# A change to a kernel

A Trainium2 kernel in raw Bass. Each change is traced through the code before it is run; then its result is given, and at the end why.

## The inputs

From the reference program:

~~~python
kernel_name = 'mk_flamingo_gated_d2_seqx_r4_2a418d'
~~~

The reference program's inputs, by name, type and shape:

~~~text
x: float32 [8, 100, 256]
ctx_768: float32 [8, 361, 192]
mask_BxS2_bk0: bool [8, 361]
g_xattn: float32 [2]
g_ffn: float32 [2]
L0_xattn_Wq: float32 [256, 512]
L0_xattn_Wk: float32 [192, 512]
L0_xattn_Wv: float32 [192, 512]
L0_xattn_Wo: float32 [512, 256]
L0_xattn_bo: float32 [256]
L0_ffn_wf: float32 [256, 256]
L0_ffn_uf: float32 [256, 256]
L0_ffn_bf: float32 [256]
L0_ffn_wi: float32 [256, 256]
L0_ffn_ui: float32 [256, 256]
L0_ffn_bi: float32 [256]
L0_ffn_wc: float32 [256, 256]
L0_ffn_uc: float32 [256, 256]
L0_ffn_bc: float32 [256]
L0_ffn_wo: float32 [256, 256]
L0_ffn_uo: float32 [256, 256]
L0_ffn_bo: float32 [256]
L0_ffn_in_c: float32 [256]
L1_xattn_ln_x_g: float32 [192]
L1_xattn_ln_x_b: float32 [192]
L1_xattn_ln_l_g: float32 [256]
L1_xattn_ln_l_b: float32 [256]
L1_xattn_qn_g: float32 [64]
L1_xattn_kn_g: float32 [64]
L1_xattn_Wq: float32 [256, 256]
L1_xattn_Wkv: float32 [512, 192]
L1_xattn_Wlkv: float32 [512, 256]
L1_xattn_Wo: float32 [256, 256]
L1_xattn_bo: float32 [256]
L1_ffn_router_w: float32 [32, 256]
L1_ffn_router_bias: float32 [32]
L1_ffn_gate_w: float32 [32, 128, 256]
L1_ffn_up_w: float32 [32, 128, 256]
L1_ffn_down_w: float32 [32, 256, 128]
L1_ffn_sgate_w: float32 [512, 256]
L1_ffn_sup_w: float32 [512, 256]
L1_ffn_sdown_w: float32 [256, 512]
~~~

## The kernel

This version passes the check below. Parts that the changes do not touch are left out, as marked.

~~~python
import concourse.bass as bass
from concourse import mybir
from contextlib import ExitStack
NB = 8
S = 100
D = 256
KD = D // 128
C = 192
CR = C - 128
L = 361
LT = 3
LP = LT * 128
LR = L - 2 * 128
H0 = 8
H1 = 4
DH = 64
I0 = H0 * DH
I1 = H1 * DH
NK1 = LP + S
NE = 32
NSH = 4
TOK = NB * S
HALF = TOK // 2
BIG = 1e30
class Jobs:
    def __init__(self, banks, seq):
        self.banks = banks
        self.at, self.kind, self.count, self.high = {}, {}, {}, {}
# ... lines 29 to 31 left out
        for n, (key, kind) in enumerate(seq):
# ... lines 33 to 40 left out
    def bank(self, key):
        return self.banks[self.at[key] % len(self.banks)]
    def done(self, key):
        return self.at[key] + 1
    def emptied(self, key):
        return self.count[key]
# ... lines 47 to 49 left out
def build(nc, x, ctx, ctx_t, mask, rows, gate_rows, cols, w0, wo0, wffn, wlat, wctx, wo1, wrt, wmoe, ident_in, sel_in, out):
    F = mybir.dt.float32
    R = mybir.dt.float32r
    BF = mybir.dt.bfloat16
# ... lines 54 to 56 left out
    LE = L + 1
    with ExitStack() as stack, ExitStack() as early, ExitStack() as mid, ExitStack() as late:
        def sb(name, shape, dt=F, where=stack):
            return where.enter_context(nc.sbuf_tensor(name, shape, dt))
        def sem(name):
# ... lines 62 to 73 stand in the diff
        unit = sb("unit", [128, 1])
        nhalf = sb("nhalf", [128, 16])
        X = sb("X", [S, NB, D])
        xnfull = sb("XN", [128, NB * D])
        XN = xnfull[0:S, :].rearrange("p (b n) -> p b n", b=NB)
        WH = sb("WH", [128, 8 * KD * D], R)
        WL = sb("WL", [128, 8 * KD * D], R)
        Wrt = sb("Wrt", [128, KD, NE])
        P = sb("P", [S, 3, 512])
        PTs = sb("PTs", [128, 2, 4 * S])
        osb = sb("osb", [S, 2, I0])
        oTh = sb("oTh", [128, 2, 4, S], R)
        oTl = sb("oTl", [128, 2, 4, S], R)
        bn = sb("bn", [S, 6])
        bnc = sb("bnc", [128, LT, 6])
        MV = sb("MV", [128, 4, NB, 2])
        RS = sb("RS", [128, 4, NB])
# ... lines 91 to 100 left out
        bob = sb("bob", [S, 3, D])
        lmax = sb("lmax", [S, NB])
        lsum = sb("lsum", [S, NB])
        lrec = sb("lrec", [S, NB])
        def halves(t, lo, hi, k):
            return t[:, lo:hi].rearrange("p (k n) -> p k n", k=k)
        WF = [t[:, :].rearrange("p (g k n) -> p g k n", g=8, k=KD) for t in (WH, WL)]
# ... lines 108 to 128 stand in the diff
        v1flat = V1[:, :, :, :].rearrange("p b t n -> p (b t n)")
        ctok = xnfull[:, 0:2 * LT * C].rearrange("p (s t n) -> p s t n", s=2, t=LT)
        cval = xnfull[:, 2 * LT * C:2 * LT * C + 2 * LP].rearrange("p (k n) -> p k n", k=2)
        cells = [sb(n, [128, KD, S], R, mid) for n in ("cellH", "cellL")]
        mask8 = sb("mask8", [1, NB, L], mybir.dt.uint8, mid)
# ... lines 134 to 144 left out
        after = mid
# ... lines 146 to 165 left out
        w3f = take(v1flat, NB * 3 * NE, S).rearrange("p (b i n) -> p b i n", b=NB, i=3)
        w3b = take(v1flat, NB * 3 * NE // 2, S).bitcast(BF).rearrange("p (b n) -> p b n", b=NB)
        wT3 = take(v1flat, TOK // 2, 96).bitcast(BF)
# ... lines 169 to 181 stand in the diff
                 "st1", "rs1", "xn1", "j2", "e2a", "e2v", "h2",
                 "gated", "sigd", "tand", "celld", "cell_hi", "cell_lo",
                 "cst", "crs", "cnd", "cvald", "cnh", "cnl", "ksqd", "kss", "knd", "wctx_split", "lat_hi", "lat_lo",
                 "st2", "rs2", "z2d", "zh", "zl", "j3", "e3a", "e3v", "h3", "qss", "qknd",
                 "st3", "rs3", "y4", "j4", "e4v", "lsub", "lexp", "w3r",
# ... lines 187 to 210 stand in the diff
            if t + 1 < NB:
                seq += [(("ct", t + 1, i), "dve") for i in range(LT)]
            if t > 0:
                seq += [(("kt", t - 1, i), "dve") for i in range(LT)]
        J2 = Jobs([bank[0], bank[1], bank[6], bank[7]], seq)
# ... lines 216 to 218 left out
        seq = []
# ... lines 220 to 225 left out
        HEADS0 = NB * H0
        SBANK = [bank[2], bank[3], bank[6]]
        block = stack.enter_context(nc.Block())
        @block.sync
        def _(sp):
# ... lines 231 to 263 stand in the diff
                load_ck(b)
            sp.wait_ge(j2, len(J2.left))
            sp.wait_ge(cell_lo, NB + 1)
            sp.dma_start(rawlat[:, 0:6 * D].rearrange("p (k n) -> p k n", k=KD), wlat.rearrange("(k p) n -> p k n", p=128)).then_inc(ld_lat, 16)
            sp.dma_start(rawlat[:, 6 * D:8 * D].rearrange("p (k n) -> p k n", k=KD), wo1.rearrange("(k p) n -> p k n", p=128)).then_inc(ld_lat, 16)
            sp.wait_ge(pvd, HEADS0 + NB * H1)
# ... lines 270 to 284 left out
        def _(pool):
            chain = [0]
            def own(ins):
                chain[0] += 1
                ins.then_inc(plink, 1)
                pool.wait_ge(plink, chain[0])
            def split(dst, src, done):
                own(pool.tensor_copy(dst[0], src))
# ... lines 293 to 349 stand in the diff
                power(rstdc[:, s, :], mvc[:, s, :, 1], LT).then_inc(crs, 1)
# ... lines 351 to 403 left out
        def _(pe):
            def empty(jobs, key, ev):
                before = jobs.before(key)
                if before:
                    pe.wait_ge(ev[before[0]], before[1])
            def emptied(jobs, key, ev):
                eng, n = jobs.emptied(key)
                pe.wait_ge(ev[eng], n)
# ... lines 412 to 414 left out
            def product(dst, w, v, start, stop, skip=False):
                pe.matmul(dst, w[0], v[0], start=start, stop=False, skip_group_check=skip)
                pe.matmul(dst, w[0], v[1], start=False, stop=False, skip_group_check=skip)
                return pe.matmul(dst, w[1], v[0], start=False, stop=stop, skip_group_check=skip)
# ... lines 419 to 438 left out
            def values(g, h, bt, vals, rows_):
# ... lines 440 to 447 left out
            def heads(n, g0, sc, pv, tiles):
                for h in range(n):
                    turn(g0 + h, tiles)
                    if h + 3 < n:
                        sc(h + 3)
                    if h:
                        pv(h - 1)
                pv(n - 1)
            def turn_rows(jobs, key, sem_out, src, n):
# ... lines 457 to 547 stand in the diff
                for i in range(LT):
                    key = ("ct", b, i)
# ... lines 550 to 552 left out
                    m.then_inc(j2, 1)
# ... lines 554 to 587 left out
            def gates_c(t):
                pe.wait_ge(cell_hi, t + 1)
                for low in range(2):
                    if low:
                        pe.wait_ge(cell_lo, t + 1)
                    for g in range(3):
                        for m in range(KD):
                            for k in range(KD):
# ... lines 596 to 599 left out
                                else:
                                    for half in w:
                                        pe.matmul(gate_out(t, g, m), half, cells[0][:, k, :], start=False, stop=False,
# ... lines 603 to 610 stand in the diff
                gates_c(t)
# ... lines 612 to 619 left out
            pe.wait_ge(e2v, J2.total["dve"])
# ... lines 621 to 627 stand in the diff
                    key = ("hx", b)
                    empty(J3, key, E3)
                    dst = J3.bank(key)[0:S, 0:D]
# ... lines 631 to 646 left out
                def sc(h):
                    o = 64 * (h % 2)
                    score(HEADS0 + r * H1 + h, qT1[o:o + 64, r, h // 2, :], kT1[o:o + 64, r, h // 2, :], NK1, maskb[0:1, r, :])
                def pv(h):
                    values(HEADS0 + r * H1 + h, h, NB + r, lambda i, k: V1[0:k, r, i, h * DH:(h + 1) * DH], [128, 128, 128, S])
# ... lines 652 to 760 left out
        def _(act):
            def job(sem_in, jobs, key):
# ... lines 763 to 769 stand in the diff
                if g >= 3:
                    act.wait_ge(ptd, g - 2)
                act.activation(P[:, g % 3, 0:nk], SBANK[g % 3][0:S, 0:nk], ACT.Exp, bias=nmax[:, g:g + 1],
                               accum_out=esum[:, g:g + 1]).then_inc(expd, 1)
            def turned(g, tiles):
                act.wait_ge(ptd, g + 1)
                if g >= 2:
                    act.wait_ge(pvd, g - 1)
                copy(PTs[:, g % 2, 0:tiles * S], bank[4 + g % 2][:, 0:tiles * S]).then_inc(pt_a, 1)
            def heads(n, g0, nk, tiles):
                for h in range(n):
                    if (g0 + h) % 2 == 0:
                        turned(g0 + h, tiles)
                    if h + 3 < n:
# ... lines 784 to 818 stand in the diff
                    act.wait_ge(j2, J2.done(("kv", b - 1, LT - 1)))
                copy(cnT[0][:, :, :], cval).then_inc(cnh, 1)
# ... lines 821 to 916 left out
        def _(dve):
            chain = [0]
            def own(ins):
                chain[0] += 1
                ins.then_inc(link, 1)
                dve.wait_ge(link, chain[0])
            def job(sem_in, jobs, key):
                dve.wait_ge(sem_in, jobs.done(key))
            def stats(src, p, b, done):
# ... lines 926 to 930 left out
                dve.tensor_scalar(mv[:, 1:2], mv[:, 1:2], 1e-5, None, ALU.add).then_inc(done, 1)
            def standardise(b, p):
                return dve.tensor_scalar(XN[:, b, :], X[:, b, :], MV[0:S, p, b, 0:1], RS[0:S, p, b:b + 1], ALU.subtract, ALU.mult)
            def low(jobs, key, hsem, dst, src, hi):
                dve.wait_ge(hsem, jobs.high[key])
# ... lines 936 to 960 stand in the diff
                dve.wait_ge(scored, g + 1)
                dve.tensor_reduce(nmax[:, g:g + 1], SBANK[g % 3][0:S, 0:nk], AX.X, ALU.max, negate=True).then_inc(maxed, 1)
            def turned(g, tiles):
                dve.wait_ge(ptd, g + 1)
                dve.wait_ge(pvd, g - 1) if g >= 2 else None
                dve.tensor_copy(PTs[:, g % 2, 0:tiles * S], bank[4 + g % 2][:, 0:tiles * S]).then_inc(pt_v, 1)
            def heads(n, g0, nk, tiles):
                for h in range(n):
                    if (g0 + h) % 2:
                        turned(g0 + h, tiles)
                    if h + 3 < n:
                        maximum(g0 + h + 3, nk)
            def normalise(bt, g0, n):
# ... lines 974 to 980 left out
            def output(jobs, j, h, e, b, gain, n):
                s = b % 2
                key = ("ot", b)
                src = chunks(jobs.bank(key)[:, 0:n * S], n)
                low(jobs, key, h, oTl[:, s, 0:n, :], src, oTh[:, s, 0:n, :]).then_inc(e, 1)
                key = ("wo", b)
                job(j, jobs, key)
# ... lines 988 to 1028 stand in the diff
                dve.tensor_copy(cells[0][:, :, :], cell[:, t % 2, :, :]).then_inc(cell_hi, 1)
                dve.wait_ge(cell_hi, t + 1)
                dve.tensor_tensor(cells[1][:, :, :], cell[:, t % 2, :, :], cells[0][:, :, :].bitcast(F), ALU.subtract).then_inc(cell_lo, 1)
# ... lines 1032 to 1071 left out
            def key_turn(b):
                for i in range(LT):
                    key = ("kt", b, i)
                    job(j2, J2, key)
                    dve.tensor_copy(kT1[:, b, :, i * 128:(i + 1) * 128], chunks(J2.bank(key)[:, 0:D], KD)).then_inc(e2v, 1)
            dve.wait_ge(j1, len(J1.left))
# ... lines 1078 to 1088 stand in the diff
            context_stats(1)
# ... lines 1090 to 1114 left out
            for r in ROUNDS:
# ... lines 1116 to 1162 left out
                if real(r + 2):
                    b = r + 2
                    dve.wait_ge(e3a, J3.emptied(("qk", b))[1])
                    own(dve.tensor_reduce(ssq[:, b, :], sqs.rearrange("p (h d) -> p h d", d=DH), AX.X, ALU.add))
                    dve.tensor_scalar(ssq[:, b, :], ssq[:, b, :], 1.0 / DH, 1e-16, ALU.mult, ALU.max).then_inc(qss, 1)
                if real(r):
                    heads(H1, HEADS0 + r * H1, NK1, 4)
                    normalise(NB + r, HEADS0 + r * H1, H1)
# ... lines 1171 to 1177 stand in the diff
            def router_2():
                dve.wait_ge(lexp, 1)
# ... lines 1180 to 1255 left out
    def chunks(w):
        return w.reshape(-1, KD, 128, 128).transpose(0, 2, 1, 3).reshape(-1, 128, D)
# ... lines 1258 to 1293 left out
~~~

## The check

Each version is built for the chip and then run in the instruction-level simulator with its race detector on. The run must end, and the outputs must be finite and agree with the reference within bounds. A version can fail by a data race, a semaphore race, a deadlock, NaN or inf, wrong values, a read of memory that it has not written, or a refusal by the build. The simulator fills memory that was never written with NaN and refuses most reads of bytes that still belong to an earlier tile. The race detector takes semaphore waits and drains, with what follows from them, as order. Queue order serves between TensorE's matmuls and transposes, except in the row-tile case below; on another engine it does not order a compute instruction's write after an earlier compute instruction's read, whatever the distance. It also counts as data races, when nothing orders them, two engines on one PSUM bank and 32-partition quadrant, reads included; two matmuls from different row tiles of one tiling mode into one bank and quadrant; and two Pool instructions in which different Q7 cores both read or both write the same 16 partitions, the cores being counted from each operand's start partition. A wait on an engine's compute instruction covers its earlier compute instructions. Most reads of SBUF or PSUM bytes last written under another tensor's name are refused, padding included.

## Change 1, to the kernel above

~~~diff
--- before.py
+++ after.py
@@ -62,12 +62,12 @@
             return stack.enter_context(nc.semaphore(name))
         ident = sb("ident", [128, 128])
         identb = sb("identb", [128, 128], BF)
-        ROWS = 4 + 3 * D + NE
+        ROWS = 4 + NE
         rowb = sb("rowb", [128, ROWS])
         GB = sb("GB", [2, 4 * D], R)
         ones2 = sb("ones2", [2, 128], R)
         onesb = sb("onesb", [1, 128], BF)
-        maskb = sb("maskb", [1, NB, NK1], BF)
+        maskb = sb("maskb", [2, NB, NK1], BF)
         colv = sb("colv", [128, 12])
         gains = sb("gains", [128, 4])
         qk_gain = sb("qk_gain", [128, 1])
@@ -108,21 +108,21 @@
         Wlat = [halves(t, 0, 6 * D, KD) for t in (WH, WL)]
         Wo1 = [halves(t, 6 * D, 8 * D, KD) for t in (WH, WL)]
         Wexp = [halves(t, 8 * D, 14 * D, 2) for t in (WH, WL)]
+        xTH = sb("xTH", [128, KD, TOK], R)
+        xTL = sb("xTL", [128, KD, TOK], R)
         W0 = [sb(n, [128, 4, KD, I0], R, early) for n in ("W0H", "W0L")]
         Wk0, Wv0, Wq0, Wo0 = ([t[:, i, :, :] for t in W0] for i in range(4))
         Wo0 = [t.rearrange("p k (a n) -> p (k a) n", n=D) for t in Wo0]
         kT0 = [sb(n, [128, 2, 4, LE], R, early) for n in ("kT0H", "kT0L")]
         v0 = sb("v0", [128, 2, LT, I0], F, early)
         cT = sb("cT", [128, 2, 2, LE], F, early)
-        cTs = [sb(n, [128, 2, LE], R, early) for n in ("cTH", "cTL")]
-        qT0 = [sb(n, [128, 2, 4, S], R, early) for n in ("qT0H", "qT0L")]
-        xnT0 = [sb(n, [128, 2, KD, S], R, early) for n in ("xnT0H", "xnT0L")]
-        raw = sb("raw", [128, 8 * KD * D], F, early)
-        GBraw = P[0:2, 1:3, :].rearrange("p a n -> p (a n)")
-        GBlow = osb[0:2, :, :].rearrange("p a n -> p (a n)")
+        cTs = [sb(n, [128, 2, 2, LE], R, early) for n in ("cTH", "cTL")]
+        qT0 = [sb(n, [128, 2, 4, 2 * S], R, early) for n in ("qT0H", "qT0L")]
+        xnT0 = [sb(n, [128, KD, 2 * S], R, early) for n in ("xnT0H", "xnT0L")]
+        raw = sb("raw", [128, 2, KD * I0], F, early)
+        rawq = xnfull[:, 4 * D:8 * D]
+        GBraw = maskb[:, :, :].rearrange("p b n -> p (b n)")[:, 0:8 * D].bitcast(F)
         early.close()
-        xTH = sb("xTH", [128, KD, TOK], R, mid)
-        xTL = sb("xTL", [128, KD, TOK], R, mid)
         kT1 = sb("kT1", [128, NB, KD, NK1], F, mid)
         V1 = sb("V1", [128, NB, LT + 1, I1], F, mid)
         k1flat = kT1[:, :, :, :].rearrange("p b k n -> p (b k n)")
@@ -169,13 +169,13 @@
         sel = take(v1flat, NE * 64, 96).bitcast(BF)
         mid.close()
         bank = [stack.enter_context(nc.psum_tensor(f"bank{i}", [128, 512], F)) for i in range(8)]
-        names = ["ld_x", "ld_small", "ld_wk", "ld_wv", "ld_wq", "ld_wo", "ld_wf", "ld_w1", "ld_lat", "ld_sel", "ld_mask",
+        names = ["ld_x", "ld_small", "ld_wk", "ld_wv", "ld_wq", "ld_wo", "ld_w1", "ld_lat", "ld_sel", "ld_mask",
                  "init",
                  "initv",
                  "link",
                  "plink",
                  "alink",
-                 "tanh_g", "wsplit0", "wo_split", "wf_split", "gb_split", "ct_split",
+                 "tanh_g", "whi", "wsplit0", "wo_split", "wf_split", "gb_split", "ct_split",
                  "st0", "rs0", "xn0",
                  "j1", "e1a", "e1v", "h1",
                  "scored", "maxed", "expd", "ptd", "pt_a", "pt_v", "pvd", "normed",
@@ -187,24 +187,29 @@
                  "g_ready", "u_ready", "wb_ready", "sild", "wbd", "swd", "prodd", "hhi", "hlo", "downd", "wes",
                  "oev", "oea", "jf", "fin", "stored"]
         sems = {n: sem(n) for n in names}
-        (ld_x, ld_small, ld_wk, ld_wv, ld_wq, ld_wo, ld_wf, ld_w1, ld_lat, ld_sel, ld_mask, init, initv, link, plink, alink,
-         tanh_g, wsplit0, wo_split, wf_split, gb_split, ct_split, st0, rs0, xn0, j1, e1a, e1v, h1, scored, maxed, expd, ptd,
+        (ld_x, ld_small, ld_wk, ld_wv, ld_wq, ld_wo, ld_w1, ld_lat, ld_sel, ld_mask, init, initv, link, plink, alink,
+         tanh_g, whi, wsplit0, wo_split, wf_split, gb_split, ct_split, st0, rs0, xn0, j1, e1a, e1v, h1, scored, maxed, expd, ptd,
          pt_a, pt_v, pvd, normed, st1, rs1, xn1, j2, e2a, e2v, h2, gated, sigd, tand, celld, cell_hi, cell_lo, cst, crs, cnd,
          cvald, cnh, cnl, ksqd, kss, knd, wctx_split, lat_hi, lat_lo, st2, rs2, z2d, zh, zl, j3, e3a, e3v, h3, qss, qknd,
          st3, rs3, y4, j4, e4v, lsub, lexp, w3r, g_ready, u_ready, wb_ready, sild, wbd, swd, prodd, hhi, hlo, downd, wes,
          oev, oea, jf, fin, stored) = (sems[n] for n in names)
         ld_ct = [sem("ld_ct0"), sem("ld_ct1")]
         ld_ck = [sem("ld_ck0"), sem("ld_ck1")]
+        ld_wf = [sem("ld_wf0"), sem("ld_wf1")]
         ld_we = [sem("ld_we0"), sem("ld_we1")]
-        seq = []
-        for b in range(NB + 1):
-            if b < NB:
-                seq += [(("k", b, c), "both") for c in range(4)] + [(("xt", b), "both"), (("v", b, 0), "act"), (("v", b, 1), "act"),
-                                                                    (("q", b), "both"), (("v", b, 2), "dve")]
-            if b > 0:
-                seq += [(("ot", b - 1), "both"), (("wo", b - 1), "dve")]
-        J1 = Jobs(bank[0:2], seq)
-        seq = [(("xt", b), "both") for b in range(NB)] + [(("ct", 0, i), "dve") for i in range(LT)]
+        def beside0(b, h):
+            n = b + 1
+            table = {0: [("x1", b - 2), ("xt", n)], 1: [("k", n, 0)], 2: [("q", n, 0), ("ot", b - 1)], 3: [("q", n, 1), ("k", n, 1)],
+                     4: [("k", n, 2), ("wo", b - 1)], 5: [("k", n, 3)], 6: [("v", n, 0), ("v", n, 1)], 7: [("v", n, 2)]}
+            return [key for key in table[h] if 0 <= key[1] < NB and (key[0] not in ("xt", "q") or key[1] % 2 == 0)]
+        BEFORE0 = [("xt", 0)] + [("k", 0, c) for c in range(4)] + [("q", 0, i) for i in range(2)] + [("v", 0, i) for i in range(LT)]
+        AFTER0 = [("x1", NB - 2), ("ot", NB - 1), ("wo", NB - 1), ("x1", NB - 1)]
+        def left_by(key):
+            if key[0] == "v":
+                return "dve" if key[2] == LT - 1 else "act"
+            return "dve" if key[0] == "wo" else "both"
+        J1 = Jobs(bank[0:2], [(key, left_by(key)) for key in BEFORE0 + [k for b in range(NB) for h in range(H0) for k in beside0(b, h)] + AFTER0])
+        seq = [(("ct", 0, i), "dve") for i in range(LT)]
         for t in range(NB + 1):
             if t < NB:
                 seq += [(("kv", t, i), "act") for i in range(LT)]
@@ -231,33 +236,43 @@
             def load_ct(b):
                 s = b % 2
                 if b >= 2:
-                    sp.wait_ge(ct_split, 2 * (b - 1))
+                    sp.wait_ge(ct_split, b - 1)
                 sp.dma_start(cT[:, s, :, :], ctx_t[:, b, :].rearrange("(k p) n -> p k n", p=128)).then_inc(ld_ct[s], 16)
             def load_ck(b):
                 s = b % 2
                 if b >= 2:
                     sp.wait_ge(j2, J2.done(("ct", b - 2, LT - 1)))
                 sp.dma_start(ctok[:, s, :, :], ctx[b, :, :].rearrange("(t p) c -> p t c", p=128)).then_inc(ld_ck[s], 16)
-            rawk = raw[:, :].rearrange("p (g k n) -> p g k n", g=4, k=KD)
+            def as_rows(w):
+                return w.rearrange("(k p) n -> p k n", p=128)
             load_ct(0)
             for g, s in ((0, ld_wk), (1, ld_wv)):
-                sp.dma_start(rawk[:, g, :, :], w0[g, :, :].rearrange("(k p) n -> p k n", p=128)).then_inc(s, 16)
-            sp.dma_start(X[:, :, :], x.rearrange("b s d -> s b d")).then_inc(ld_x, 16)
-            sp.dma_start(ident[:, :], ident_in).then_inc(ld_x, 16)
-            sp.dma_start(rawk[:, 2, :, :], w0[2, :, :].rearrange("(k p) n -> p k n", p=128)).then_inc(ld_wq, 16)
-            sp.dma_start(raw[:, 6 * I0:8 * I0].rearrange("p (k n) -> p k n", k=4), wo0.rearrange("(k p) n -> p k n", p=128)).then_inc(ld_wo, 16)
+                sp.dma_start(raw[:, g, :].rearrange("p (k n) -> p k n", k=KD), as_rows(w0[g, :, :])).then_inc(s, 16)
+                if g == 0:
+                    sp.dma_start(ident[:, :], ident_in).then_inc(ld_x, 16)
+                    sp.dma_start(X[:, :, :], x.rearrange("b s d -> s b d")).then_inc(ld_x, 16)
+                    sp.dma_start(rawq.rearrange("p (k n) -> p k n", k=KD), as_rows(w0[2, :, :])).then_inc(ld_wq, 16)
             load_ct(1)
-            sp.dma_start(Wrt[:, :, :], wrt.rearrange("(k p) n -> p k n", p=128)).then_inc(ld_w1, 16)
-            sp.wait_ge(wsplit0, 3)
-            sp.wait_ge(wo_split, 1)
-            sp.dma_start(raw[:, :].rearrange("p (g k n) -> p g k n", g=8, k=KD), wffn.rearrange("g (k p) n -> p g k n", p=128)).then_inc(ld_wf, 16)
-            for b in range(2, NB):
+            sp.wait_ge(wsplit0, 1)
+            sp.dma_start(raw[:, 0, :].rearrange("p (k n) -> p k n", k=4), as_rows(wo0)).then_inc(ld_wo, 16)
+            sp.dma_start(Wrt[:, :, :], as_rows(wrt)).then_inc(ld_w1, 16)
+            for i in range(4):
+                if i == 0:
+                    sp.wait_ge(wsplit0, 2)
+                elif i == 1:
+                    sp.wait_ge(wo_split, 1)
+                else:
+                    sp.wait_ge(wf_split, i - 1)
+                sp.dma_start(raw[:, (i + 1) % 2, :].rearrange("p (g k n) -> p g k n", g=2, k=KD),
+                             wffn[2 * i:2 * i + 2, :, :].rearrange("g (k p) n -> p g k n", p=128)).then_inc(ld_wf[(i + 1) % 2], 16)
+                if i + 2 < NB:
+                    load_ct(i + 2)
+            for b in range(6, NB):
                 load_ct(b)
             sp.wait_ge(j1, len(J1.left))
-            sp.wait_ge(wf_split, 8)
+            sp.wait_ge(wf_split, 4)
             sp.dma_start(ctxraw[:, :, :], wctx.rearrange("(k p) n -> p k n", p=128)).then_inc(ld_w1, 16)
             sp.dma_start(mask8[:, :, :], mask).then_inc(ld_mask, 16)
-            sp.wait_ge(j2, J2.done(("xt", NB - 1)))
             load_ck(0)
             load_ck(1)
             for b in range(2, NB):
@@ -293,57 +308,53 @@
                 pool.tensor_tensor(dst[1], src, dst[0].bitcast(F), ALU.subtract).then_inc(done, 1)
             def power(dst, src, width):
                 return pool.tensor_tensor(dst, src, nhalf[0:dst.shape[0], 0:width], ALU.pow)
-            pool.dma_start(rowb[:, :], rows.partition_broadcast(128)).then_inc(ld_small, 16)
+            pool.dma_start(rowb[:, 0:4], rows[0:4].partition_broadcast(128)).then_inc(ld_small, 16)
+            pool.dma_start(bob[:, :, :], rows[4:4 + 3 * D].partition_broadcast(S)).then_inc(ld_small, 16)
             pool.dma_start(colv[:, :], cols).then_inc(ld_small, 16)
             pool.dma_start(GBraw, gate_rows).then_inc(ld_small, 16)
+            pool.dma_start(rowb[:, 4:ROWS], rows[4 + 3 * D:4 + 3 * D + NE].partition_broadcast(128)).then_inc(ld_small, 16)
             pool.memset(nhalf[:, :], -0.5).then_inc(init, 1)
             pool.memset(unit[:, :], 1.0).then_inc(init, 1)
-            own(pool.memset(P[:, 0, :], 0.0))
-            pool.tensor_scalar(ones2[:, :], P[0:2, 0, 0:128], 1.0, None, ALU.add).then_inc(init, 2)
+            own(pool.memset(P[:, :, :], 0.0))
+            pool.tensor_scalar(ones2[:, :], P[0:2, 0, 0:128], 1.0, None, ALU.add).then_inc(init, 1)
             pool.memset(onesb[:, :], 1.0).then_inc(init, 1)
             def split_ct(b):
                 s = b % 2
                 pool.wait_ge(ld_ct[s], 16 * (b // 2 + 1))
-                if b:
-                    pool.wait_ge(j1, J1.done(("v", b - 1, 2)))
-                own(pool.tensor_copy(cTs[0][:, :, :], cT[:, s, :, :]))
-                pool.tensor_tensor(cTs[1][:, :, :], cT[:, s, :, :], cTs[0][:, :, :].bitcast(F), ALU.subtract).then_inc(ct_split, 2)
-            split_ct(0)
-            pool.wait_ge(init, 5)
-            pool.wait_ge(st0, 1)
-            power(RS[0:S, 0, 0:1], MV[0:S, 0, 0, 1:2], 1).then_inc(rs0, 1)
-            pool.wait_ge(ld_small, 48)
-            pool.wait_ge(ld_x, 32)
-            own(pool.tensor_copy(GB[:, :], GBraw))
-            own(pool.tensor_tensor(GBlow, GBraw, GB[:, :].bitcast(F), ALU.subtract))
-            own(pool.tensor_scalar(GBlow, GBlow, ident[0:2, 1:2], None, ALU.mult))
-            own(pool.tensor_scalar(GBraw, GB[:, :].bitcast(F), ident[0:2, 0:1], None, ALU.mult))
-            pool.tensor_tensor(GB[:, :], GBraw, GBlow, ALU.add).then_inc(gb_split, 1)
-            pool.wait_ge(gb_split, 1)
-            own(pool.memset(P[:, 1:3, :], 0.0))
-            pool.tensor_copy(lrec[0:1, 0:1], P[0:1, 1, 0:1]).then_inc(init, 1)
+                pool.wait_ge(ct_split, b)
+                if b >= 2:
+                    pool.wait_ge(j1, J1.done(("v", b - 2, 2)))
+                own(pool.tensor_copy(cTs[0][:, s, :, :], cT[:, s, :, :]))
+                pool.tensor_tensor(cTs[1][:, s, :, :], cT[:, s, :, :], cTs[0][:, s, :, :].bitcast(F), ALU.subtract).then_inc(ct_split, 1)
+            pool.wait_ge(init, 4)
+            def power0(b):
+                pool.wait_ge(st0, b + 1)
+                power(RS[0:S, 0, b:b + 1], MV[0:S, 0, b, 1:2], 1).then_inc(rs0, 1)
+            power0(0)
+            power0(1)
+            split_ct(1)
             pool.wait_ge(ld_wo, 16)
-            split([Wo0[i].rearrange("p k n -> p (k n)") for i in range(2)], raw[:, 6 * I0:8 * I0], wo_split)
+            split([Wo0[i].rearrange("p k n -> p (k n)") for i in range(2)], raw[:, 0, :], wo_split)
             for b in range(NB):
-                if b + 1 < NB:
-                    pool.wait_ge(st0, b + 2)
-                    power(RS[0:S, 0, b + 1:b + 2], MV[0:S, 0, b + 1, 1:2], 1).then_inc(rs0, 1)
-                    split_ct(b + 1)
+                if b + 2 < NB:
+                    split_ct(b + 2)
+                    power0(b + 2)
                 if b:
                     pool.wait_ge(st1, b)
                     power(RS[0:S, 1, b - 1:b], MV[0:S, 1, b - 1, 1:2], 1).then_inc(rs1, 1)
-                if b == 0:
-                    pool.wait_ge(ld_wf, 16)
-                n = KD * D
-                split([WH[:, b * n:(b + 1) * n], WL[:, b * n:(b + 1) * n]], raw[:, b * n:(b + 1) * n], wf_split)
+                if b < 4:
+                    n = 2 * KD * D
+                    pool.wait_ge(ld_wf[(b + 1) % 2], 16 * (b // 2 + 1))
+                    split([WH[:, b * n:(b + 1) * n], WL[:, b * n:(b + 1) * n]], raw[:, (b + 1) % 2, :], wf_split)
             pool.wait_ge(st1, NB)
             power(RS[0:S, 1, NB - 1:NB], MV[0:S, 1, NB - 1, 1:2], 1).then_inc(rs1, 1)
             pool.wait_ge(ld_w1, 32)
             split([Wctx[i][:, :, :] for i in range(2)], ctxraw[:, :, :], wctx_split)
             pool.wait_ge(ld_mask, 16)
+            pool.wait_ge(gb_split, 1)
             own(pool.memset(maskb[:, :, 0:LP], -BIG))
             own(pool.memset(maskb[:, :, LP:NK1], 0.0))
-            pool.tensor_scalar(maskb[:, :, 0:L], mask8[:, :, :], BIG, -BIG, ALU.mult, ALU.add).then_inc(init, 1)
+            pool.tensor_scalar(maskb[0:1, :, 0:L], mask8[:, :, :], BIG, -BIG, ALU.mult, ALU.add).then_inc(init, 1)
             def context_scale(b):
                 s = b % 2
                 pool.wait_ge(cst, b + 1)
@@ -457,91 +468,93 @@
                 for k in range(n):
                     m = pe.transpose(jobs.bank(key)[:, k * S:(k + 1) * S], src[:, k * 128:(k + 1) * 128], ident[0:S, 0:S])
                 m.then_inc(sem_out, 1)
-            def project(b):
-                s = b % 2
-                pe.wait_ge(ct_split, 2 * (b + 1))
-                if b == 0:
-                    pe.wait_ge(wsplit0, 1)
-                for c in range(4):
-                    key = ("k", b, c)
-                    empty(J1, key, E1)
+            def beside(key):
+                name, b = key[0:2]
+                empty(J1, key, E1)
+                dst = J1.bank(key)
+                if name == "xt":
+                    pe.wait_ge(xn0, b + 2)
+                    for k in range(KD):
+                        for i in range(2):
+                            m = pe.transpose(dst[:, (k * 2 + i) * S:(k * 2 + i + 1) * S], XN[:, b + i, k * 128:(k + 1) * 128], ident[0:S, 0:S])
+                elif name == "x1":
+                    pe.wait_ge(xn1, b + 1)
+                    turn_rows(J1, key, j1, XN[:, b, :], KD)
+                elif name == "k":
+                    c = key[2]
+                    pe.wait_ge(ct_split, b + 1)
+                    if b == 0:
+                        pe.wait_ge(wsplit0, 1)
                     for k, r in ((0, 128), (1, CR)):
-                        m = product(J1.bank(key)[:, 0:LE], [w[0:r, k, c * 128:(c + 1) * 128] for w in Wk0],
-                                    [t[0:r, k, :] for t in cTs], k == 0, k == 1)
-                    m.then_inc(j1, 1)
-                key = ("xt", b)
-                pe.wait_ge(xn0, b + 1)
-                empty(J1, key, E1)
-                turn_rows(J1, key, j1, XN[:, b, :], KD)
-                def values_of(i):
-                    key = ("v", b, i)
+                        m = product(dst[:, 0:LE], [w[0:r, k, c * 128:(c + 1) * 128] for w in Wk0],
+                                    [t[0:r, b % 2, k, :] for t in cTs], k == 0, k == 1)
+                elif name == "v":
+                    i = key[2]
                     n = min(128, L - i * 128)
-                    if b == 0 and i == 0:
+                    if b == 0:
                         pe.wait_ge(wsplit0, 2)
-                    empty(J1, key, E1)
                     for k, r in ((0, 128), (1, CR)):
-                        m = product(J1.bank(key)[0:n, :], [t[0:r, k, i * 128:i * 128 + n] for t in cTs],
+                        m = product(dst[0:n, :], [t[0:r, b % 2, k, i * 128:i * 128 + n] for t in cTs],
                                     [w[0:r, k, :] for w in Wv0], k == 0, k == 1)
-                    m.then_inc(j1, 1)
-                values_of(0)
-                values_of(1)
-                key = ("q", b)
-                if b == 0:
-                    pe.wait_ge(wsplit0, 3)
-                emptied(J1, ("xt", b), E1)
-                empty(J1, key, E1)
-                for c in range(4):
-                    for k in range(KD):
-                        m = product(J1.bank(key)[:, c * S:(c + 1) * S], [w[:, k, c * 128:(c + 1) * 128] for w in Wq0],
-                                    [t[:, s, k, :] for t in xnT0], k == 0, k == KD - 1)
+                elif name == "q":
+                    if b == 0:
+                        pe.wait_ge(wsplit0, 3)
+                    emptied(J1, ("xt", b), E1)
+                    for i in range(2):
+                        c = key[2] * 2 + i
+                        for k in range(KD):
+                            m = product(dst[:, i * 2 * S:(i + 1) * 2 * S], [w[:, k, c * 128:(c + 1) * 128] for w in Wq0],
+                                        [t[:, k, :] for t in xnT0], k == 0, k == KD - 1)
+                elif name == "ot":
+                    pe.wait_ge(normed, b + 1)
+                    turn_rows(J1, key, j1, osb[:, b % 2, :], 4)
+                else:
+                    if b == 0:
+                        pe.wait_ge(wo_split, 1)
+                    emptied(J1, ("ot", b), E1)
+                    for c in range(4):
+                        m = product(dst[0:S, 0:D], [t[:, b % 2, c, :] for t in (oTh, oTl)], [w[:, c, :] for w in Wo0], c == 0, c == 3)
+                if name in ("x1", "ot"):
+                    return
                 m.then_inc(j1, 1)
-                values_of(2)
-            def output0(b):
-                s = b % 2
-                key = ("ot", b)
-                pe.wait_ge(normed, b + 1)
-                empty(J1, key, E1)
-                turn_rows(J1, key, j1, osb[:, s, :], 4)
-                emptied(J1, key, E1)
-                key = ("wo", b)
-                empty(J1, key, E1)
-                for c in range(4):
-                    m = product(J1.bank(key)[0:S, 0:D], [t[:, s, c, :] for t in (oTh, oTl)], [w[:, c, :] for w in Wo0], c == 0, c == 3)
-                m.then_inc(j1, 1)
+            def score0(g):
+                b, h = divmod(g, H0)
+                o = 64 * (h % 2)
+                if h == 0:
+                    emptied(J1, ("q", b - b % 2, 1), E1)
+                if h % 2 == 0:
+                    emptied(J1, ("k", b, h // 2), E1)
+                lo = b % 2 * S
+                score(g, [t[o:o + 64, b // 2 % 2, h // 2, lo:lo + S] for t in qT0], [t[o:o + 64, b % 2, h // 2, :] for t in kT0], LE, None)
+            def values0(g):
+                b, h = divmod(g, H0)
+                if h == 0:
+                    for i in range(LT):
+                        emptied(J1, ("v", b, i), E1)
+                values(g, h, b, lambda i, k: v0[0:k, b % 2, i, h * DH:(h + 1) * DH], [128, 128, LR])
             pe.wait_ge(ld_x, 32)
-            for b in range(NB):
-                s = b % 2
-                project(b)
-                def sc(h):
-                    o = 64 * (h % 2)
-                    score(b * H0 + h, [t[o:o + 64, s, h // 2, :] for t in qT0], [t[o:o + 64, s, h // 2, :] for t in kT0], LE, None)
-                def pv(h):
-                    if h == 0:
-                        for i in range(LT):
-                            emptied(J1, ("v", b, i), E1)
-                    values(b * H0 + h, h, b, lambda i, k: v0[0:k, s, i, h * DH:(h + 1) * DH], [128, 128, LR])
-                emptied(J1, ("q", b), E1)
-                for h in range(3):
-                    sc(h)
-                if b:
-                    if b == 1:
-                        pe.wait_ge(wo_split, 1)
-                    output0(b - 1)
-                if b == 0:
-                    pe.wait_ge(init, 6)
-                heads(H0, b * H0, sc, pv, LT)
-            output0(NB - 1)
-            pe.wait_ge(wf_split, 8)
+            for key in BEFORE0:
+                beside(key)
+            for g in range(3):
+                score0(g)
+            pe.wait_ge(init, 4)
+            for g in range(HEADS0):
+                turn(g, LT)
+                if g + 3 < HEADS0:
+                    score0(g + 3)
+                for key in beside0(g // H0, g % H0):
+                    beside(key)
+                if g:
+                    values0(g - 1)
+            values0(HEADS0 - 1)
+            for key in AFTER0:
+                beside(key)
+            pe.wait_ge(wf_split, 4)
             pe.wait_ge(gb_split, 1)
             pe.wait_ge(e1v, J1.total["dve"])
             pt_wait(HEADS0 - 2)
             pt_wait(HEADS0 - 1)
             pe.wait_ge(normed, NB)
-            for b in range(NB):
-                key = ("xt", b)
-                pe.wait_ge(xn1, b + 1)
-                empty(J2, key, E2)
-                turn_rows(J2, key, j2, XN[:, b, :], KD)
             def context_turn(b):
                 s = b % 2
                 pe.wait_ge(cnd, b + 1)
@@ -603,8 +616,6 @@
                                                   skip_group_check=True)
                         if low and g:
                             last.then_inc(gated, 1)
-            for b in range(NB):
-                emptied(J2, ("xt", b), E2)
             gates_x(0)
             context_turn(0)
             for t in range(NB):
@@ -621,7 +632,7 @@
             pe.wait_ge(e2a, J2.total["act"])
             pe.wait_ge(cell_lo, NB + 1)
             pe.wait_ge(tand, NB)
-            pe.wait_ge(init, 7)
+            pe.wait_ge(init, 5)
             def round1(r):
                 if real(r + 4):
                     b = r + 4
@@ -763,7 +774,17 @@
                 act.wait_ge(sem_in, jobs.done(key))
             def copy(dst, src, scale=1.0):
                 return act.activation(dst, src, ACT.Copy, scale=scale)
-            act.wait_ge(ld_small, 48)
+            def high(dst, src):
+                act.activation(dst, src, ACT.Copy).then_inc(whi, 1)
+            act.wait_ge(ld_ct[0], 16)
+            high(cTs[0][:, 0, :, :], cT[:, 0, :, :])
+            act.wait_ge(ld_wk, 16)
+            high(W0[0][:, 0, :, :], raw[:, 0, :].rearrange("p (k n) -> p k n", k=KD))
+            act.wait_ge(ld_wq, 16)
+            high(W0[0][:, 2, :, :], rawq.rearrange("p (k n) -> p k n", k=KD))
+            act.wait_ge(ld_wv, 16)
+            high(W0[0][:, 1, :, :], raw[:, 1, :].rearrange("p (k n) -> p k n", k=KD))
+            act.wait_ge(ld_small, 80)
             act.activation(gains[:, :], rowb[:, 0:4], ACT.Tanh).then_inc(tanh_g, 1)
             def exps(g, nk):
                 act.wait_ge(maxed, g + 1)
@@ -784,35 +805,45 @@
                         exps(g0 + h + 3, nk)
             def chunks(ap, k):
                 return ap.rearrange("p (k n) -> p k n", k=k)
-            act.wait_ge(init, 6)
-            for b in range(NB):
+            def beside(key):
+                name, b = key[0:2]
                 s = b % 2
-                if b >= 2:
-                    act.wait_ge(scored, H0 * (b - 1))
-                for c in range(4):
-                    job(j1, J1, ("k", b, c))
-                    copy(kT0[0][:, s, c, :], J1.bank(("k", b, c))[:, 0:LE]).then_inc(h1, 1)
-                job(j1, J1, ("xt", b))
-                copy(xnT0[0][:, s, :, :], chunks(J1.bank(("xt", b))[:, 0:KD * S], KD)).then_inc(h1, 1)
-                if b >= 2:
-                    act.wait_ge(pvd, H0 * (b - 1))
-                for i in range(2):
-                    job(j1, J1, ("v", b, i))
-                    copy(v0[:, s, i, :], J1.bank(("v", b, i))[:, :]).then_inc(e1a, 1)
-                job(j1, J1, ("q", b))
-                copy(qT0[0][:, s, :, :], chunks(J1.bank(("q", b))[:, 0:4 * S], 4), DH ** -0.5).then_inc(h1, 1)
-                for h in range(3):
-                    exps(b * H0 + h, L)
-                if b:
-                    job(j1, J1, ("ot", b - 1))
-                    copy(oTh[:, 1 - s, :, :], chunks(J1.bank(("ot", b - 1))[:, 0:4 * S], 4)).then_inc(h1, 1)
-                heads(H0, b * H0, L, LT)
-            job(j1, J1, ("ot", NB - 1))
-            copy(oTh[:, (NB - 1) % 2, :, :], chunks(J1.bank(("ot", NB - 1))[:, 0:4 * S], 4)).then_inc(h1, 1)
+                src = J1.bank(key)
+                if name == "wo" or key[0:1] + key[2:] == ("v", LT - 1):
+                    return
+                job(j1, J1, key)
+                if name == "xt":
+                    copy(xnT0[0][:, :, :], chunks(src[:, 0:4 * S], KD)).then_inc(h1, 1)
+                elif name == "x1":
+                    copy(xTH[:, :, b * S:(b + 1) * S], chunks(src[:, 0:KD * S], KD)).then_inc(h1, 1)
+                elif name == "k":
+                    if key[2] == 0 and b >= 2:
+                        act.wait_ge(scored, H0 * (b - 1))
+                    copy(kT0[0][:, s, key[2], :], src[:, 0:LE]).then_inc(h1, 1)
+                elif name == "v":
+                    if key[2] == 0 and b >= 2:
+                        act.wait_ge(pvd, H0 * (b - 1))
+                    copy(v0[:, s, key[2], :], src[:, :]).then_inc(e1a, 1)
+                elif name == "q":
+                    i = key[2] * 2
+                    copy(qT0[0][:, b // 2 % 2, i:i + 2, :], chunks(src[:, 0:4 * S], 2), DH ** -0.5).then_inc(h1, 1)
+                else:
+                    copy(oTh[:, s, :, :], chunks(src[:, 0:4 * S], 4)).then_inc(h1, 1)
+            for key in BEFORE0:
+                beside(key)
+            act.wait_ge(init, 4)
+            for g in range(3):
+                exps(g, L)
+            for g in range(HEADS0):
+                if g % 2 == 0:
+                    turned(g, LT)
+                if g + 3 < HEADS0:
+                    exps(g + 3, L)
+                for key in beside0(g // H0, g % H0):
+                    beside(key)
+            for key in AFTER0:
+                beside(key)
             act.wait_ge(j1, len(J1.left))
-            for b in range(NB):
-                job(j2, J2, ("xt", b))
-                copy(xTH[:, :, b * S:(b + 1) * S], chunks(J2.bank(("xt", b))[:, 0:KD * S], KD)).then_inc(h2, 1)
             def context_high(b):
                 act.wait_ge(cvald, b + 1)
                 if b:
@@ -936,25 +967,19 @@
                 return dve.tensor_tensor(dst, src, hi.bitcast(F), ALU.subtract)
             def chunks(ap, k):
                 return ap.rearrange("p (k n) -> p k n", k=k)
-            rawk = raw[:, :].rearrange("p (g k n) -> p g k n", g=4, k=KD)
-            for g, arrived in ((0, ld_wk), (1, ld_wv), (2, ld_wq)):
-                if g == 2:
-                    dve.wait_ge(ld_x, 32)
-                    stats(X[:, 0, :], 0, 0, st0)
-                dve.wait_ge(arrived, 16)
-                own(dve.tensor_copy(W0[0][:, g, :, :], rawk[:, g, :, :]))
-                dve.tensor_tensor(W0[1][:, g, :, :], rawk[:, g, :, :], W0[0][:, g, :, :].bitcast(F), ALU.subtract).then_inc(wsplit0, 1)
-            dve.tensor_copy(identb[:, :], ident[:, :]).then_inc(initv, 1)
-            dve.wait_ge(tanh_g, 1)
-            GATE = (0, 2, 1)
-            for i in range(3):
-                dve.tensor_scalar(bob[:, i, :], rowb[0:S, 4 + i * D:4 + (i + 1) * D], gains[0:S, GATE[i]:GATE[i] + 1], None,
-                                  ALU.mult).then_inc(initv, 1)
-            own(dve.tensor_scalar(qk_gain[:, :], colv[:, 8:9], colv[:, 9:10], DH ** -0.5, ALU.mult, ALU.mult))
-            dve.wait_ge(initv, 4)
-            def normalise_rows(b):
-                dve.wait_ge(rs0, b + 1)
-                standardise(b, 0).then_inc(xn0, 1)
+            def low_part(dst, src, hi, n, done):
+                dve.wait_ge(whi, n)
+                dve.tensor_tensor(dst, src, hi.bitcast(F), ALU.subtract).then_inc(done, 1)
+            low_part(cTs[1][:, 0, :, :], cT[:, 0, :, :], cTs[0][:, 0, :, :], 1, ct_split)
+            low_part(W0[1][:, 0, :, :], raw[:, 0, :].rearrange("p (k n) -> p k n", k=KD), W0[0][:, 0, :, :], 2, wsplit0)
+            dve.wait_ge(ld_x, 32)
+            stats(X[:, 0, :], 0, 0, st0)
+            stats(X[:, 1, :], 0, 1, st0)
+            dve.wait_ge(rs0, 1)
+            standardise(0, 0).then_inc(xn0, 1)
+            dve.wait_ge(rs0, 2)
+            standardise(1, 0).then_inc(xn0, 1)
+            def put_bias(b):
                 dve.wait_ge(xn0, b + 1)
                 own(dve.tensor_tensor(X[:, b, :], X[:, b, :], bob[:, 0, :], ALU.add))
             def maximum(g, nk):
@@ -988,41 +1013,92 @@
                 dve.scalar_tensor_tensor(out=X[:, b, :], in0=jobs.bank(key)[0:S, 0:D], scalar=gain, in1=X[:, b, :],
                                          op0=ALU.mult, op1=ALU.add).then_inc(e, 1)
                 dve.wait_ge(e, jobs.emptied(key)[1])
-            normalise_rows(0)
-            for b in range(NB):
+            def beside(key):
+                name, b = key[0:2]
                 s = b % 2
-                if b + 1 < NB:
-                    stats(X[:, b + 1, :], 0, b + 1, st0)
-                for c in range(4):
-                    key = ("k", b, c)
-                    low(J1, key, h1, kT0[1][:, s, c, :], J1.bank(key)[:, 0:LE], kT0[0][:, s, c, :]).then_inc(e1v, 1)
-                key = ("xt", b)
-                low(J1, key, h1, xnT0[1][:, s, :, :], chunks(J1.bank(key)[:, 0:KD * S], KD), xnT0[0][:, s, :, :]).then_inc(e1v, 1)
-                key = ("q", b)
-                dve.wait_ge(h1, J1.high[key])
-                dve.scalar_tensor_tensor(out=qT0[1][:, s, :, :].rearrange("p k n -> p (k n)"), in0=J1.bank(key)[:, 0:4 * S], scalar=DH ** -0.5,
-                                         in1=qT0[0][:, s, :, :].bitcast(F).rearrange("p k n -> p (k n)"),
-                                         op0=ALU.mult, op1=ALU.subtract).then_inc(e1v, 1)
-                key = ("v", b, 2)
-                job(j1, J1, key)
-                dve.tensor_copy(v0[0:LR, s, 2, :], J1.bank(key)[0:LR, :]).then_inc(e1v, 1)
-                for h in range(3):
-                    maximum(b * H0 + h, L)
-                if b:
-                    output(J1, j1, h1, e1v, b - 1, gains[0:S, 0:1], 4)
+                src = J1.bank(key)
+                if name == "xt":
+                    low(J1, key, h1, xnT0[1][:, :, :], chunks(src[:, 0:4 * S], KD), xnT0[0][:, :, :]).then_inc(e1v, 1)
+                elif name == "x1":
+                    low(J1, key, h1, xTL[:, :, b * S:(b + 1) * S], chunks(src[:, 0:KD * S], KD), xTH[:, :, b * S:(b + 1) * S]).then_inc(e1v, 1)
+                elif name == "k":
+                    c = key[2]
+                    low(J1, key, h1, kT0[1][:, s, c, :], src[:, 0:LE], kT0[0][:, s, c, :]).then_inc(e1v, 1)
+                elif name == "v":
+                    if key[2] == LT - 1:
+                        job(j1, J1, key)
+                        dve.tensor_copy(v0[0:LR, s, 2, :], src[0:LR, :]).then_inc(e1v, 1)
+                elif name == "q":
+                    i = key[2] * 2
+                    dve.wait_ge(h1, J1.high[key])
+                    dve.scalar_tensor_tensor(out=qT0[1][:, b // 2 % 2, i:i + 2, :].rearrange("p k n -> p (k n)"), in0=src[:, 0:4 * S],
+                                             scalar=DH ** -0.5, in1=qT0[0][:, b // 2 % 2, i:i + 2, :].bitcast(F).rearrange("p k n -> p (k n)"),
+                                             op0=ALU.mult, op1=ALU.subtract).then_inc(e1v, 1)
+                elif name == "ot":
+                    low(J1, key, h1, oTl[:, s, :, :], chunks(src[:, 0:4 * S], 4), oTh[:, s, :, :]).then_inc(e1v, 1)
+                else:
+                    job(j1, J1, key)
+                    dve.scalar_tensor_tensor(out=X[:, b, :], in0=src[0:S, 0:D], scalar=gains[0:S, 0:1], in1=X[:, b, :],
+                                             op0=ALU.mult, op1=ALU.add).then_inc(e1v, 1)
+                    dve.wait_ge(e1v, J1.emptied(key)[1])
+            def put_gate_biases():
+                own(dve.tensor_copy(GB[:, :], GBraw))
+                own(dve.tensor_tensor(GBraw, GBraw, GB[:, :].bitcast(F), ALU.subtract))
+                own(dve.tensor_scalar(GB[:, :], GB[:, :].bitcast(F), ident[0:2, 0:1], None, ALU.mult))
+                dve.scalar_tensor_tensor(out=GB[:, :], in0=GBraw, scalar=ident[0:2, 1:2], in1=GB[:, :].bitcast(F),
+                                         op0=ALU.mult, op1=ALU.add).then_inc(gb_split, 1)
+            for key in BEFORE0:
+                if key == ("q", 0, 0):
+                    low_part(W0[1][:, 2, :, :], rawq.rearrange("p (k n) -> p k n", k=KD), W0[0][:, 2, :, :], 3, wsplit0)
+                if key == ("v", 0, 2):
+                    pass
+                if key == ("k", 0, 1):
+                    low_part(W0[1][:, 1, :, :], raw[:, 1, :].rearrange("p (k n) -> p k n", k=KD), W0[0][:, 1, :, :], 4, wsplit0)
+                beside(key)
+            for g in range(3):
+                maximum(g, L)
+            for g in range(HEADS0):
+                b, h = divmod(g, H0)
+                if g % 2:
+                    turned(g, LT)
+                if g + 3 < HEADS0:
+                    maximum(g + 3, L)
+                if b == 0 and h == 0:
+                    dve.wait_ge(tanh_g, 1)
+                    GATE = (0, 2, 1)
+                    for i in range(3):
+                        dve.tensor_scalar(bob[:, i, :], bob[:, i, :], gains[0:S, GATE[i]:GATE[i] + 1], None, ALU.mult).then_inc(initv, 1)
+                    dve.tensor_copy(identb[:, :], ident[:, :]).then_inc(initv, 1)
+                    own(dve.tensor_scalar(qk_gain[:, :], colv[:, 8:9], colv[:, 9:10], DH ** -0.5, ALU.mult, ALU.mult))
+                    dve.wait_ge(initv, 4)
+                if b == 0 and h in (3, 4):
+                    put_bias(h - 3)
+                if b == 1 and h == 0:
+                    put_gate_biases()
+                if h == 1 and b:
+                    normalise(b - 1, (b - 1) * H0, H0)
+                for key in beside0(b, h):
+                    beside(key)
+                if h == 3 and b + 2 < NB:
+                    stats(X[:, b + 2, :], 0, b + 2, st0)
+                if h == 5 and b:
                     stats(X[:, b - 1, :], 1, b - 1, st1)
-                heads(H0, b * H0, L, LT)
-                normalise(b, b * H0, H0)
-                if b + 1 < NB:
-                    normalise_rows(b + 1)
-                if b:
+                if h == 6 and b + 2 < NB:
+                    dve.wait_ge(rs0, b + 3)
+                    if b + 2 == 4:
+                        dve.wait_ge(wsplit0, 3)
+                    standardise(b + 2, 0).then_inc(xn0, 1)
+                    put_bias(b + 2)
+                if h == 7 and b:
                     dve.wait_ge(rs1, b)
                     standardise(b - 1, 1).then_inc(xn1, 1)
-            b = NB - 1
-            output(J1, j1, h1, e1v, b, gains[0:S, 0:1], 4)
-            stats(X[:, b, :], 1, b, st1)
-            dve.wait_ge(rs1, NB)
-            standardise(b, 1).then_inc(xn1, 1)
+            normalise(NB - 1, (NB - 1) * H0, H0)
+            for key in AFTER0:
+                if key == ("x1", NB - 1):
+                    stats(X[:, NB - 1, :], 1, NB - 1, st1)
+                    dve.wait_ge(rs1, NB)
+                    standardise(NB - 1, 1).then_inc(xn1, 1)
+                beside(key)
             def cell_parts(t):
                 if t:
                     dve.wait_ge(gated, 2 * t)
@@ -1078,11 +1154,6 @@
             for k in range(KD):
                 own(dve.tensor_copy(cell[:, 0, k, :], colv[:, 10 + k:11 + k].broadcast_to([128, S])))
             cell_parts(0)
-            for b in range(NB):
-                key = ("xt", b)
-                low(J2, key, h2, xTL[:, :, b * S:(b + 1) * S], chunks(J2.bank(key)[:, 0:KD * S], KD),
-                    xTH[:, :, b * S:(b + 1) * S]).then_inc(e2v, 1)
-            dve.wait_ge(j2, J2.done(("xt", NB - 1)))
             own(dve.memset(cval[:, 1, :], 0.0))
             context_stats(0)
             context_norm(0)
@@ -1171,7 +1242,7 @@
             def router_1():
                 dve.wait_ge(j4, 1)
                 own(dve.tensor_tensor(logit, bank[2][0:S, 0:NB * NE].rearrange("p (b n) -> p b n", b=NB),
-                                      rowb[0:S, 4 + 3 * D:ROWS].unsqueeze(1).broadcast_to([S, NB, NE]), ALU.add))
+                                      rowb[0:S, 4:ROWS].unsqueeze(1).broadcast_to([S, NB, NE]), ALU.add))
                 own(dve.memset(prob[:, :, NE:NE + 8], -1.0))
                 own(dve.tensor_reduce(lmax[:, :], logit, AX.X, ALU.max))
                 dve.tensor_tensor(logit, logit, lmax[:, :].unsqueeze(2).broadcast_to([S, NB, NE]), ALU.subtract).then_inc(lsub, 1)
~~~

### Trace

1. The hunks, in order.
- Space: `rowb` shrinks to 36 columns, `maskb` gains a second partition, and `xTH`/`xTL` move to `stack`. `cTs` and `qT0` double, `xnT0` holds a pair of batches, and `raw` halves. `rawq` lies in `xnfull`, `GBraw` in `maskb`.
- Semaphores: `whi` is new, `ld_wf` becomes a pair, `init` ends at 5, and `ct_split` steps by 1.
- `J1` is rebuilt from `BEFORE0`, `beside0` and `AFTER0`; the `xt` jobs leave `J2`.
- sync: new load order through the `raw` halves.
- Pool: split DMAs for `rows`, `power0`, `split_ct` from batch 1, and four `wf` splits.
- PE, ACT and DVE: one flat loop over 64 heads, with jobs woven in by `beside`.
- DVE: gate biases, in-place `bob`, and a new schedule of `stats`/`standardise`. The router reads `rowb[0:S, 4:ROWS]`.

2. Space at the early peak. Early tensors: W0 32768, kT0 23168, v0 12288, cT 5792, cTs 11584, qT0 12800, xnT0 3200, raw 8192, so 109792 bytes. The printed `stack` tensors, with xTH/xTL at 12800 and WH/WL at 32768, come to about 99352. Together that is 209144 bytes of about 208 KiB usable, as the Trainium skill gives in its SBUF page. Lines 91 to 100 are left out, so the total cannot be formed; this is a risk and not a finding.

3. Are the `raw` halves reused safely? ACT counts `whi` as cTs 1, Wk 2, Wq 3, Wv 4. DVE's `low_part` waits 2 for Wk, 4 for Wv (at `("k", 0, 1)`) and 3 for Wq (at `("q", 0, 0)`), which raises `wsplit0` to 1, 2, 3. The load of wo into half 0 waits `wsplit0` 1; wf 0 into half 1 waits 2; wf 1 waits `wo_split` 1; wf 2 and 3 wait `wf_split` 1 and 2. Each `wsplit0` wait covers both readers, since DVE itself waited for ACT. Pool waits `ld_wf[1]` 16, `ld_wf[0]` 16, `ld_wf[1]` 32, `ld_wf[0]` 32, which matches. `rawq` covers XN rows 4 to 7, and row 4 is first standardised after `dve.wait_ge(wsplit0, 3)`. Closed.

4. Is `GBraw` sound? 8*D is 2048 bf16 elements of the 3872 in a row, which gives 1024 floats, the width of GB. Five DMAs give `ld_small` 80; ACT waits 80 before `tanh_g`, and DVE waits `tanh_g` at head 0 before `put_gate_biases` at head 8. Partition 0 ends with the high part and partition 1 with the low part. Pool's memset of `maskb` waits `gb_split` 1.

5. `init`: nhalf, unit, ones2 and onesb make 4, and the mask makes 5. The printed waits are 4 and 5. The memset of P passes through `own` and precedes the fourth increment. In the printed lines the counts agree.

6. Is the DMA into `bob[:, :, :]` legal with `rows[4:4 + 3 * D].partition_broadcast(S)`? The destination has shape [100, 3, 256] and the source by its form [100, 768]. The element counts agree; the Trainium skill does not say whether the builder demands equal shapes. It stays a risk.

7. cT and cTs. `ct_split` is 1 from DVE for batch 0, then Pool's `split_ct(b)` waits b and adds one. `load_ct(2)` waits 1, and `load_ct(3)` waits 2. `split_ct(2)` waits for `("v", 0, 2)`, the last PE read of slot 0. Pool's trip b = 0 performs `split_ct(2)` then `power0(2)`, which waits `st0` 3, given by DVE at head 3. PE's `("k", 2, 0)` at head 9 needs `ct_split` 3, which that trip supplies. These lines order the slots.

8. Does the normalisation of the input rows keep ahead of `xt`? PE does `pe.wait_ge(xn0, b + 2)` and then transposes XN rows b and b+1. First trip: `("xt", 0)` in `BEFORE0` waits 2; DVE standardised rows 0 and 1 before its own `BEFORE0` loop. It is met.

9. Second trip. `beside0(1, 0)` has n = 2, and the table gives `("x1", -1)` and `("xt", 2)`. The filter drops the first and keeps the second, because 2 is even. So at g = 8 PE runs `turn(8, LT)`, `score0(11)` and then waits `xn0` >= 4 for `("xt", 2)`.

10. Who raises `xn0` to 4? The initial two standardises give 2. The loop raises it only under `if h == 6 and b + 2 < NB`, with `standardise(b + 2, 0).then_inc(xn0, 1)`. At b = 0, h = 6 (g = 6) row 2 makes it 3. Row 3 comes at b = 1, h = 6, which is g = 14. No other printed line of DVE increments `xn0`: `put_bias` only waits on it, and `standardise(..., 1)` increments `xn1`.

11. Can DVE reach g = 14? At g = 8 it runs `maximum(11, L)`, which PE's `score0(11)` allows, then `put_gate_biases`, then `beside(("xt", 2))`. That calls `low(J1, key, h1, ...)`, whose first line is `dve.wait_ge(hsem, jobs.high[key])`. The count for this key comes from ACT's `copy(xnT0[0]...)` at its own g = 8. ACT comes there through `job(j1, J1, key)`, waiting for the `j1` increment that PE gives after the transposes of `("xt", 2)`.

12. Could another increment satisfy those waits? ACT walks the same key list in the same order; its later `h1` increments stand behind this job. PE is in order and stands at the `xn0` wait, so no later `j1` arrives. Pool's `power0(3)` in trip b = 1 waits `st0` 4, which comes from `stats(X[:, 3, :], ...)` at DVE g = 11, also behind the blocked wait. So PE waits for DVE at g = 14, DVE waits for ACT at g = 8, and ACT waits for PE at g = 8: a closed cycle on every schedule.

13. Remaining places. `xTH`/`xTL` are written by `x1` into their own tensors now, and the wait on `j1` at its full count follows. The router's slice `rowb[0:S, 4:ROWS]` matches the fifth DMA. X's bias at heads 3, 4 and 6 precedes its `wo` use.

14. Weighing. The unknowns at the build are the unprinted part of the space sum and the shape of the `bob` DMA; neither is shown to fail. The cycle at head 8 is certain from printed lines: row 3 is normalised six heads after the pair transpose that needs it. No printed data race, and no read of unwritten bytes, comes before it. The run is expected to stop there with PE, ACT and DVE waiting on each other.

Verdict before the run: it deadlocks (chance of passing: 4 in 100).

### Result

The version deadlocked.

~~~text
DeadlockException: Deadlock detected!
simulate(): machine quiescent with 31 timeline(s) still parked — deadlock:
  core 0 I-202: parked on SemWait { wait: SyncWait { sync_type: semaphore, id: 122, ant_name: Some("st0"), wait_mode: sem_ge_imm, wait_value: Some(4), wait_reg: None }, receive_overhead_ns: 35 }
  core 0 I-4716: parked on SemWait { wait: SyncWait { sync_type: semaphore, id: 125, ant_name: Some("j1"), wait_mode: sem_ge_imm, wait_value: Some(18), wait_reg: None }, receive_overhead_ns: 8 }
  core 0 I-5775: parked on SemWait { wait: SyncWait { sync_type: semaphore, id: 128, ant_name: Some("h1"), wait_mode: sem_ge_imm, wait_value: Some(12), wait_reg: None }, receive_overhead_ns: 7 }
  core 0 I-75: parked on SemWait { wait: SyncWait { sync_type: semaphore, id: 119, ant_name: Some("wf_split"), wait_mode: sem_ge_imm, wait_value: Some(2), wait_reg: None }, receive_overhead_ns: 0 }
  core 0 I-826: parked on SemWait { wait: SyncWait { sync_type: semaphore, id: 124, ant_name: Some("xn0"), wait_mode: sem_ge_imm, wait_value: Some(4), wait_reg: None }, receive_overhead_ns: 29 }
[cut]
~~~

## Trying a fix

Steps 9 to 12 found this cycle. The first message line is Pool in `power0(3)` at `st0` 4, then ACT at `j1` 18, DVE at `h1` 12, sync likely at `wf_split` 2, and PE at `xn0` 4. The message is cut there. The repair must normalise row 3 before head 8, and each later odd row before its pair transpose.

~~~diff
--- before.py
+++ after.py
@@ -333,4 +333,5 @@
             power0(0)
             power0(1)
+            power0(2)
             split_ct(1)
             pool.wait_ge(ld_wo, 16)
@@ -339,5 +340,6 @@
                 if b + 2 < NB:
                     split_ct(b + 2)
-                    power0(b + 2)
+                if b + 3 < NB:
+                    power0(b + 3)
                 if b:
                     pool.wait_ge(st1, b)
@@ -976,8 +978,11 @@
             stats(X[:, 0, :], 0, 0, st0)
             stats(X[:, 1, :], 0, 1, st0)
+            stats(X[:, 2, :], 0, 2, st0)
             dve.wait_ge(rs0, 1)
             standardise(0, 0).then_inc(xn0, 1)
             dve.wait_ge(rs0, 2)
             standardise(1, 0).then_inc(xn0, 1)
+            dve.wait_ge(rs0, 3)
+            standardise(2, 0).then_inc(xn0, 1)
             def put_bias(b):
                 dve.wait_ge(xn0, b + 1)
@@ -1072,5 +1077,5 @@
                     own(dve.tensor_scalar(qk_gain[:, :], colv[:, 8:9], colv[:, 9:10], DH ** -0.5, ALU.mult, ALU.mult))
                     dve.wait_ge(initv, 4)
-                if b == 0 and h in (3, 4):
+                if b == 0 and h in (3, 4, 5):
                     put_bias(h - 3)
                 if b == 1 and h == 0:
@@ -1080,14 +1085,14 @@
                 for key in beside0(b, h):
                     beside(key)
-                if h == 3 and b + 2 < NB:
-                    stats(X[:, b + 2, :], 0, b + 2, st0)
+                if h == 3 and b + 3 < NB:
+                    stats(X[:, b + 3, :], 0, b + 3, st0)
                 if h == 5 and b:
                     stats(X[:, b - 1, :], 1, b - 1, st1)
-                if h == 6 and b + 2 < NB:
-                    dve.wait_ge(rs0, b + 3)
-                    if b + 2 == 4:
+                if h == 6 and b + 3 < NB:
+                    dve.wait_ge(rs0, b + 4)
+                    if b + 3 == 4:
                         dve.wait_ge(wsplit0, 3)
-                    standardise(b + 2, 0).then_inc(xn0, 1)
-                    put_bias(b + 2)
+                    standardise(b + 3, 0).then_inc(xn0, 1)
+                    put_bias(b + 3)
                 if h == 7 and b:
                     dve.wait_ge(rs1, b)
~~~

Rows 0 to 2 are normalised before the loop and row b + 3 at head 6 of batch b. Thus `xn0` reaches 4 at head 6, 6 at head 22 and 8 at head 38, before the transposes at heads 8, 24 and 40. Row 2 gets its bias at head 5, after `bob` is scaled. Row 4 still waits for `wsplit0` 3, and no space is added. The main risk is a race or wrong value later, hidden so far, partly in left-out lines. Chance of passing: 70 in 100.

The patched version passed the check.

The run confirms that moving the input normalisation one row ahead removes the deadlock, and that no race or wrong value lay hidden behind it; it was not run on a chip. The patch cures the fault and adds no wait only for the check. Row 2's `stats` and `standardise` now stand before DVE's `BEFORE0` work instead of within batch 0, and Pool's `power0(2)` stands before `split_ct(1)`. The hunks were not tested singly.

## Why change 1 failed

The rule is in the code: waits on in-order queues that form a cycle never clear. Before the change each `("xt", b)` waited `xn0` for b + 1, its own row, and `normalise_rows(b + 1)` ran at the end of DVE's batch b, so no instruction that stood before it on DVE waited for PE's `project(b + 1)`. The change asks for rows b + 1 and b + 2 together at head 0 of each odd batch b up to 5. It moved the supply of row b + 2 only to head 6 of that same batch, behind DVE's own wait for the result of the transpose. The Trainium skill's page on debugging hangs names unsatisfiable semaphore waits as a cause of hangs, so a chip would hang too (not run).

The trace in hindsight. The forecast of a deadlock was right, and steps 9 to 12 decided it. The printed waits bear them out, and the patched version, which changes only when the input rows are normalised and biased, passes. Step 2's open space sum, which rested on left-out lines, and step 6's doubt over the `bob` DMA are settled, since the patched version builds and passes with both unchanged. Step 14's view that no data race comes earlier fits both runs.

To carry over. When a consumer is changed to ask for its input earlier, or for more of it at once, count at which loop trip the producers on the other engines raise the awaited semaphore to the new count. Check that none of them must first wait, directly or through another engine, for something that the consumer gives only after that wait.
